# A change to a kernel

A Trainium2 kernel in raw Bass. Each change is traced through the code before it is run; then its result is given, and at the end why.

## The inputs

From the reference program:

~~~python
kernel_name = 'mk_metaformer_d2_conv_nchw256_r4_e6bd26'
~~~

The reference program's inputs, by name, type and shape:

~~~text
x: float32 [8, 64, 32, 32]
L0_conv_Wq: float32 [128, 64]
L0_conv_bq: float32 [128]
L0_conv_Wk: float32 [16, 64]
L0_conv_bk: float32 [16]
L0_conv_Wv: float32 [16, 64]
L0_conv_bv: float32 [16]
L0_conv_Wout: float32 [64, 128]
L0_conv_bout: float32 [64]
L0_ffn_Wr: float32 [64, 8]
L0_ffn_br: float32 [8]
L0_ffn_W1: float32 [8, 64, 128]
L0_ffn_b1: float32 [8, 128]
L0_ffn_W2: float32 [8, 128, 64]
L0_ffn_b2: float32 [8, 64]
L0_ffn_gamma: float32 [64]
L0_ffn_beta: float32 [64]
L1_conv_weight: float32 [64, 64, 3, 3]
L1_ffn_gate_w: float32 [64, 8]
L1_ffn_gate_b: float32 [8]
L1_ffn_W1: float32 [8, 64, 128]
L1_ffn_b1: float32 [8, 128]
L1_ffn_W2: float32 [8, 128, 64]
L1_ffn_b2: float32 [8, 64]
~~~

## The kernel

This version passes the check below. Parts that the changes do not touch are left out, as marked.

~~~python
from contextlib import ExitStack
import numpy as np
import concourse.bass as bass
from concourse import mybir
F32 = mybir.dt.float32
F32R = mybir.dt.float32r
I32 = mybir.dt.int32
ALU = mybir.AluOpType
ACT = mybir.ActivationFunctionType
X = mybir.AxisListType.X
B, C, H, W = 8, 64, 32, 32
S = H * W
P = 128
TILES = S // P
PAIRS = B // 2
HEADS, KD = 8, 16
E, F = 8, 128
UNITS = 4 * PAIRS
UT_ = 2
HALF = S // 2
# ... lines 21 to 23 left out
K_ID, K_CEN, K_IC, K_HEAD, K_REV, K_PAIR, K_HL = 0, 128, 256, 512, 520, 528, 530
# ... lines 25 to 27 left out
class Steps:
    def __init__(self, eng, sem, base):
        self.eng, self.sem, self.base, self.n = eng, sem, base, 0
    def done(self, instruction):
        instruction.then_inc(self.sem, 1)
        self.n += 1
    def wait(self):
        self.eng.wait_ge(self.sem, self.base + self.n)
# ... lines 36 to 52 left out
    vec=(
        "a_normalise+1 b_probs f_gated9-1 b_first f_gated10-1 b_second b_weights f_gated11-1 a_sum+2 f_gated12-1 "
        "f_gated13-1 a_ss0+2 f_gated14-1 f_gated15-1 a_zn+2 b_residual+1 b_centre+1 f_gated0 f_gated1 b_ss+1 "
        "a_residual+2 f_gated2 f_gated3 b_normalise+1 f_gated4 a_centre+2 f_gated5 f_gated6 a_ss1+2 b_logits+1 "
        "f_gated7 f_gated8"
    ).split(),
# ... lines 59 to 65 left out
ATTENTION_PLAN = dict(
    pool=(
        "qnorm0 rstd2_2-1 qnorm1 ulo2-1 rstd2_3-1 rstd1_0+1 ulo3-1 rstd1_1+1 rstd2_0 qnorm2 ulo0 rstd2_1 qnorm3 "
# ... lines 69 to 75 stand in the diff
    ).split(),
    vec=(
# ... lines 78 to 88 stand in the diff
    ).split(),
)
# ... lines 91 to 106 left out
        for par in range(2):
# ... lines 108 to 110 left out
def pair_periods(name, parts):
    parts, plan = dict(parts), ATTENTION_PLAN[name]
    assert sorted(parts) == sorted(name for name, _ in parts_of(plan))
    for p in range(-MOST_AHEAD, PAIRS + MOST_AHEAD):
        period(p, p % 2, plan, parts,
               lambda name, p, ahead: p + ahead == 0 or 0 < p + ahead < PAIRS and not name.startswith("set_"))
def largest(vec, steps, p, n, vals, rev, m, eq, rank, q, onehot):
# ... lines 118 to 129 left out
    steps.wait()
    steps.done(vec.tensor_tensor(onehot, rank, q.unsqueeze(2).broadcast_to(wide), ALU.is_equal))
def without(vec, steps, rest, first, probs):
    steps.wait()
    steps.done(vec.scalar_tensor_tensor(rest, first, -2.0, probs, ALU.mult, ALU.add))
def build(nc, x, consts, wqb, bq2, wkv, bkv, wout, bout2, wr, br, w1a, b1a, w2ta, b2ta, gammab, betab,
          wconv, wcs, gw, gbb, w1b, b1b, w2b, b2b, selb, out):
    ctx = ExitStack()
    with ctx:
        def sb(name, shape, dt=F32):
            return ctx.enter_context(nc.sbuf_tensor(name, shape, dt))
# ... lines 141 to 144 left out
        K = sb("K", [P, K_N])
        ident = K[:, K_ID:K_ID + P]
        cen = K[:, K_CEN:K_CEN + P]
        ic = K[:, K_IC:K_IC + 256]
# ... lines 149 to 153 left out
        ones_r = sb("ones_r", [C, P], F32R)
        ones = sb("ones", [E, P])
# ... lines 156 to 168 stand in the diff
        W1A = sb("W1A", [P, E, 2, F], F32R)
        B1A = sb("B1A", [F, E])
        HB = sb("HB", [F, 2, HALF])
        W2TA = HB[0:C, :, :].rearrange("p a (e f) -> p (a e) f", f=F)
        W2A = sb("W2A", [F, E, C])
        B2TA = sb("B2TA", [C, E])
        B2A = sb("B2A", [E, C])
        GAMMA = sb("GAMMA", [P, C])
        BETA = sb("BETA", [P, C])
# ... lines 178 to 193 left out
        XC = sb("XC", [P, PAIRS, S])
        T = sb("T", [P, B, TILES, C])
        U = sb("U", [P, B, TILES, C])
        UTR = sb("UTR", [P, B, S], F32R)
        XR = T[:, :, :, :].rearrange("p (q i) t c -> p q (i t c)", i=2)
# ... lines 199 to 204 left out
        XN = sb("XN", [P, 2, S])
# ... lines 206 to 224 left out
        pow_half = sb("pow_half", [P, 2 * TILES])
# ... lines 226 to 234 left out
        WI = sb("WI", [P, B, 4])
# ... lines 236 to 241 left out
        HA = XC[:, 0:2, :]
        ZA, SQA, ZN, ZG = (tiles(XN[:, k // 2, (k % 2) * HALF:(k % 2 + 1) * HALF]) for k in range(4))
        ssA = sb("ssA", [P, TILES])
        varA = sb("varA", [P, TILES])
# ... lines 246 to 251 stand in the diff
        VP = sb("VP", [P, 2, H + 2, W + 2], F32R)
        CV = sb("CV", [P, HALF])
# ... lines 254 to 267 left out
        CWT = CWTB[0:32, :].rearrange("p (k n) -> p k n", k=2)
        HG = XC[:, 2:4, :].rearrange("p a (k n) -> p (a k) n", k=2)
        ZC = QS[:, 1, :]
        OUT = W1stage[0:C, :, :].rearrange("p a n -> p (a n)")
# ... lines 272 to 283 stand in the diff
            "b_elo", "b_eT", "b_et", "b_gate", "b_lg", "b_exp", "b_top", "b_cw", "b_cwT", "b_cwt",
            "f_h", "f_gelu", "f_cw", "f_hg", "f_start", "f_w2", "f_out", "f_stored",
# ... lines 286 to 288 left out
        Q_BANK, QT_BANK, AT_BANK, UT_BANK = (2, 3), 4, (5, 6), 7
        A_BANK, B_BANK, V_BANK, H_BANK, CW_BANK, ACC_BANK = 0, 1, 2, (3, 4), (5, 6), 7
        def image(tile, b):
# ... lines 292 to 310 stand in the diff
                sp.dma_start(dst, src).then_inc(s["ld_ffn1"], 16)
            for dst, src, step, sig in ((WCstage, wconv, SET_W1A, "ld_conv"), (WCS, wcs, SET_SIGNS, "ld_conv"),
                                        (W1stage[:, :, :], w1b, SET_CONV, "ld_w1b"),
                                        (SELstage, selb, SET_W1B, "ld_sel")):
                sp.wait_ge(s["set_dve"], step)
                sp.dma_start(dst, src).then_inc(s[sig], 16)
            with sp.Fori(0, B) as b:
                sp.wait_ge(s["f_out"], b + 1)
                sp.dma_start(out[bass.ds(b, 1), :, :].rearrange("a c n -> c (a n)"), OUT).then_inc(s["f_stored"], 16)
# ... lines 320 to 326 stand in the diff
                pool.wait_ge(s[var_sem], k)
                pool.tensor_tensor(out_, var, pow_half[:, 0:n], ALU.pow).then_inc(s[rstd_sem], 1)
            def rstd1(h):
                def part(p, par):
                    cols = slice(h * TILES, (h + 1) * TILES)
                    rstd(var1[:, cols], rstd1_[:, cols], TILES, 2 * p + h + 1, "var1", "rstd1")
                return part
            def qnorm(g):
                def part(p, par):
                    n = 4 * p + g
                    pool.wait_ge(s["rqsum"], n + 1)
                    q = QS[:, n % 2, :].rearrange("p (g d) -> p g d", d=KD)
                    pool.tensor_tensor(q, q, rqsum[:, n % 2, :].unsqueeze(2).broadcast_to([P, 32, KD]), ALU.mult)\
                        .then_inc(s["qnorm"], 1)
                return part
            def rstd2_(g):
                def part(p, par):
                    n = 4 * p + g
                    rstd(var2[:, n % 2, :], rstd2[:, n % 2, :], 4, n + 1, "var2", "rstd2")
                return part
            def ulo(g):
                def part(p, par):
                    n, k = 4 * p + g, g % 2
# ... lines 350 to 369 stand in the diff
                                   B2A_b[:, bass.ds(b, 1), :].broadcast_to([P, TILES, C]),
                                   ALU.add).then_inc(s["u_biased"], 1)
# ... lines 372 to 378 left out
        def _(pe):
# ... lines 380 to 389 stand in the diff
                    ins.then_inc(s["centred"], 1)
                return part
            def xn_to_channels(h):
                def part(p, par):
                    pe.wait_ge(s["xn_tok"], 2 * p + h + 1)
                    for t in range(4 * h, 4 * h + 4):
                        ins = pe.transpose(SA[:, t * P:(t + 1) * P], XNT[:, t, :], ident)
                    ins.then_inc(s["xnT"], 1)
                return part
            def keys_values(h):
# ... lines 400 to 406 stand in the diff
            def kv_to_tokens(p, par):
                pe.wait_ge(s["kexp"], p + 1)
                for t in range(TILES):
                    ins = pe.transpose(SA[:, t * C:(t + 1) * C], KV[:, t * P:(t + 1) * P], ident[0:C, 0:C])
# ... lines 411 to 416 left out
            def context_turned(p, par):
                pe.wait_ge(s["z"], 2 * (p + 1))
                mm(ps[:, 0, 0:32], Z[:, :, :].rearrange("p h e -> p (h e)"), ident[0:32, 0:32], start=True, stop=True)\
                    .then_inc(s["ctxT"], 1)
            def context_out(p, par):
# ... lines 422 to 430 stand in the diff
                    n = 4 * p + g
# ... lines 432 to 447 stand in the diff
                def part(p, par):
                    n = 4 * p + g
                    pe.wait_ge(s["qnorm"], n + 1)
                    if n >= 1:
                        pe.wait_ge(s["qT"], n)
                    for r in range(4):
                        ins = pe.transpose(ps[:, QT_BANK, r * P:(r + 1) * P], QS[:, n % 2, r * P:(r + 1) * P], ident)
                    ins.then_inc(s["qT_ps"], 1)
                return part
            def residual(g):
                def part(p, par):
# ... lines 459 to 472 stand in the diff
            def attend(g):
# ... lines 474 to 483 left out
            def u_to_channels(g):
                def part(p, par):
                    n = 4 * p + g
                    pe.wait_ge(s["ulo"], n + 1)
                    if n >= 1:
                        pe.wait_ge(s["uT"], n)
                    for r in range(4):
                        ins = pe.transpose(ps[:, UT_BANK, r * P:(r + 1) * P].bitcast(F32R),
# ... lines 492 to 503 stand in the diff
                            ("context_out", context_out)]
# ... lines 505 to 507 left out
            pe.wait_ge(s["ld_ffn0"], LD_FFN0)
            pe.wait_ge(s["qT"], UNITS)
            pe.wait_ge(s["qsub"], UNITS)
            for e in range(E):
                ins = mm(ps[:, Q_BANK[0], e * C:(e + 1) * C], W2TA[:, e, :], ic[0:C, C:P], start=True, stop=True)
            ins.then_inc(s["set_w2"], 1)
            mm(ps[0:E, Q_BANK[1], 0:C], B2TA[:, :], ic[0:C, C:P], start=True, stop=True).then_inc(s["set_w2"], 1)
            rp = steps_of(pe, s["router_pe"])
            r_ps = ps[:, QT_BANK, :]
            pe.wait_ge(s["router_dve"], RD_U8)
            rp.done(mm(r_ps[0:E, 0:E], u8[:, :], WR[:, :], start=True, stop=True))
            pe.wait_ge(s["router_dve"], RD_P1)
            rp.done(mm(r_ps[0:E, 0:E], ones[:, 0:E], R[:, 1, :], start=True, stop=True))
            pe.wait_ge(s["router_dve"], RD_D2)
            rp.done(mm(ps[:, UT_BANK, 0:4 * B], ones[:, :], D2[:, :, :].rearrange("p b k -> p (b k)"),
                       start=True, stop=True))
            pe.wait_ge(s["router_dve"], RD_WD)
            rp.done(pe.transpose(r_ps[0:E, 0:E], R[:, 12, :], ident[0:E, 0:E]))
            pe.wait_ge(s["router_dve"], RD_WDT)
            pe.wait_ge(s["set_b2ev"], 1)
# ... lines 528 to 557 left out
                def part(b, par):
                    pe.wait_ge(s["a_vlo"], b + 1)
                    ge(pe, s["a_img"], 2 * b + h)
                    for j in range(4):
                        ins = pe.transpose(ps[:, V_BANK, j * P:(j + 1) * P].bitcast(F32R),
                                           VS[:, 4 * h + j].rearrange("p k c -> p (k c)"), ident_r[:, :])
                    ins.then_inc(s["a_vT"], 1)
# ... lines 565 to 585 left out
                def part(b, par):
                    pe.wait_ge(s["b_elo"], b + 1)
                    if h == 1:
                        pe.wait_ge(s["b_et"], 2 * b + 1)
                    for j in range(4):
                        ins = pe.transpose(ps[:, B_BANK, j * P:(j + 1) * P].bitcast(F32R),
                                           ES[:, 2 * j + h].rearrange("p k c -> p (k c)"), ident_r[:, :])
                    ins.then_inc(s["b_eT"], 1)
# ... lines 594 to 601 left out
                def part(b, par):
                    pe.wait_ge(s["b_cw"], 2 * (b + 1))
                    if h == 1:
                        pe.wait_ge(s["b_cwt"], 2 * b + 1)
                    for j in range(4):
                        ins = pe.transpose(ps[0:32, B_BANK, j * P:(j + 1) * P].bitcast(F32R),
                                           CWS[:, 4 * h + j].rearrange("p k e -> p (k e)"), ident_r[:, :])
                    ins.then_inc(s["b_cwT"], 1)
# ... lines 610 to 613 left out
                def part(b, par):
                    if m == 0:
                        pe.wait_ge(s["b_cwt"], 2 * (b + 1))
                    ge(pe, s["f_gelu"], 16 * b + m - 1)
                    for w in range(2):
                        ins = mm(ps[:, H_BANK[m % 2], :], W1B[:, e, w, :], ET[:, par, c * HALF:(c + 1) * HALF],
                                 start=(w == 0), stop=(w == 1))
                    ins.then_inc(s["f_h"], 1)
# ... lines 622 to 624 left out
                def part(b, par):
                    ge(pe, s["f_hg"], 16 * b + m - 1)
                    mm(ps[:, CW_BANK[m % 2], :], SEL[:, e, :], CWT[:, par, c * HALF:(c + 1) * HALF],
                       start=True, stop=True).then_inc(s["f_cw"], 1)
# ... lines 629 to 639 left out
                def part(b, par):
                    pe.wait_ge(s["f_hg"], 16 * b + 2 * e + 2)
                    for c in range(2):
                        ins = mm(acc[c * C:(c + 1) * C, :], W2B[:, e, :], HG[:, (2 * e + c) % 4, :],
                                 start=False, stop=(e == E - 1), skip_group_check=True)
                    ins.then_inc(s["f_w2"], 1)
                return part
            pe.wait_ge(s["set_dve"], SET_F1)
# ... lines 648 to 659 left out
        def _(vec):
            vr = vec.tensor_reduce
            tt = vec.tensor_tensor
            st = steps_of(vec, s["set_dve"])
            def split(hi, lo, whole):
# ... lines 665 to 685 stand in the diff
                split(W1A[:, :, 0, :], W1A[:, :, 1, :], W1stage[:, :, :])
                assert st.n == SET_W1A
            def set_conv(p, par):
                vec.wait_ge(s["ld_conv"], 16)
                st.done(vec.tensor_scalar(WCstage, WCstage, 0.0, 2.0, ALU.is_gt, ALU.mult))
                st.wait()
# ... lines 692 to 695 left out
                vec.wait_ge(s["ld_conv"], 32)
                st.done(vr(CSCALE[:, :], WCS, X, ALU.add, apply_absolute_value=True))
                st.wait()
                st.done(vec.tensor_scalar(CSCALE[:, :], CSCALE[:, :], 1.0 / (C * TAPS), None, ALU.mult))
                assert st.n == SET_CONV
            def set_layer1(p, par):
                vec.wait_ge(s["ld_w1b"], 16)
                split(W1B[:, :, 0, :], W1B[:, :, 1, :], W1stage[:, :, :])
                assert st.n == SET_W1B
                vec.wait_ge(s["ld_ffn1"], LD_FFN1)
                split(GW[:, 0, :], GW[:, 1, :], GWstage[:, :])
                split(B2hi[:, :], B2lo[:, :], B2stage[:, :])
                st.wait()
                vec.wait_ge(s["memsets"], 5)
                st.done(vec.tensor_scalar(B2lo[:, :], B2lo[:, :], hlmask[:, 1:2], None, ALU.mult))
                st.wait()
                st.done(vec.scalar_tensor_tensor(B2B[:, C:2 * C], f32(B2hi[:, :]), hlmask[:, 0:1], B2lo[:, :],
                                                 ALU.mult, ALU.add))
                vec.wait_ge(s["ld_sel"], 16)
                st.done(vec.tensor_copy(SEL[:, :, :], SELstage))
                assert st.n == SET_F1, st.n
            def variance(ss, var, eps, k, ss_sem, var_sem):
                vec.wait_ge(s[ss_sem], k)
# ... lines 719 to 725 stand in the diff
                return part
            def sum_squares1(h):
                def part(p, par):
                    vec.wait_ge(s["sq1"], 2 * p + h + 1)
                    cols = slice(h * TILES, (h + 1) * TILES)
                    vr(ss1[:, cols], SQ1[:, 4 * h:4 * h + 4, :].rearrange("p t (b c) -> p (t b) c", b=2), X, ALU.add)\
                        .then_inc(s["ss1"], 1)
                    variance(ss1[:, cols], var1[:, cols], LN_C_EPS, 2 * p + h + 1, "ss1", "var1")
                return part
            def normalise1(h):
                def part(p, par):
                    vec.wait_ge(s["rstd1"], 2 * p + h + 1)
                    tt(XNT[:, 4 * h:4 * h + 4, :].rearrange("p t (b c) -> p (t b) c", b=2), tiles(ps[:, h, :]),
                       rstd1_[:, h * TILES:(h + 1) * TILES].unsqueeze(2).broadcast_to([P, TILES, C]), ALU.mult)\
                        .then_inc(s["xn_tok"], 1)
# ... lines 741 to 744 left out
            def key_norm(p, par):
# ... lines 746 to 748 left out
                vec.tensor_scalar(r01[:, :], pairmask, rksum[:, 0:1], None, ALU.mult).then_inc(s["rk"], 1)
# ... lines 750 to 757 left out
            def block_diagonal(p, par):
# ... lines 759 to 763 left out
            def query_max(g):
                def part(p, par):
# ... lines 766 to 773 left out
                    tt(QS[:, n % 2, :].rearrange("p (g d) -> p g d", d=KD), q,
                       qmax[:, :].unsqueeze(2).broadcast_to([P, 32, KD]), ALU.subtract).then_inc(s["qsub"], 1)
# ... lines 776 to 786 left out
            def sum_squares2(g):
                def part(p, par):
                    n = 4 * p + g
                    vec.wait_ge(s["sq2"], n + 1)
                    vr(ss2[:, n % 2, :], SQ2[:, n % 2], X, ALU.add).then_inc(s["ss2"], 1)
                    variance(ss2[:, n % 2, :], var2[:, n % 2, :], LN_T_EPS, n + 1, "ss2", "var2")
                return part
            def normalise2(g):
                def part(p, par):
                    n, k = 4 * p + g, g % 2
                    a = ps[:, AT_BANK[k], :].rearrange("p (j b x c) -> p b j x c", j=UT_, b=2, x=2)
# ... lines 798 to 807 stand in the diff
                    vec.tensor_copy(US[:, k, :, 0, :].rearrange("p (j b) c -> p b j c", b=2),
                                    U[:, 2 * p:2 * p + 2, UT_ * g:UT_ * g + UT_, :]).then_inc(s["uhi"], 1)
                return part
# ... lines 811 to 817 stand in the diff
                             ("query_max", query_max), ("query_sum", query_sum), ("sum_squares2_", sum_squares2),
                             ("normalise2_", normalise2))])
            rd = steps_of(vec, s["router_dve"])
            vec.wait_ge(s["uT"], UNITS)
            rd.done(vr(u8[:, :], usum[:, :, :], X, ALU.add))
            assert rd.n == RD_U8
            vec.wait_ge(s["router_pe"], 1)
            rd.done(vec.scalar_tensor_tensor(R[:, 0, :], ps[0:E, QT_BANK, 0:E], 1.0 / S, BR[:, :], ALU.mult, ALU.add))
            def softmax(src, dst, m, a_step):
                rd.wait()
                rd.done(vr(RV[:, m], R[:, src, :], X, ALU.max, negate=True))
                vec.wait_ge(s["router_act"], a_step)
                rd.done(vec.reciprocal(RV[:, m + 2], RV[:, m + 1]))
                rd.wait()
# ... lines 832 to 834 left out
            vec.wait_ge(s["router_pe"], 2)
            rd.done(vec.tensor_scalar(R[:, 3, :], ps[0:E, QT_BANK, 0:E], float(S), CAPACITY, ALU.mult, ALU.max))
            rd.done(vec.tensor_scalar(R[:, 5, :], ps[0:E, QT_BANK, 0:E], float(S), CAPACITY, ALU.mult, ALU.is_gt))
            rd.wait()
            rd.done(vec.reciprocal(R[:, 4, :], R[:, 3, :]))
            rd.wait()
            rd.done(vec.tensor_scalar(R[:, 4, :], R[:, 4, :], CAPACITY, -1.0, ALU.mult, ALU.add))
            rd.wait()
# ... lines 843 to 892 left out
            def split_tokens(whole, parts, b, hi, lo, read):
                ge(vec, s[read], 2 * b)
                vec.tensor_copy(parts[:, :, 0, :], whole[:, :, :]).then_inc(s[hi], 1)
                vec.wait_ge(s[hi], b + 1)
                tt(parts[:, :, 1, :], whole[:, :, :], f32(parts[:, :, 0, :]), ALU.subtract).then_inc(s[lo], 1)
            def a_sum(b, par):
                vec.wait_ge(s["a_zT"], b + 1)
                vec.wait_ge(s["u_biased"], b + 1)
                tt(by_pairs(ZA), paired(ps[:, A_BANK, :]), by_pairs(image(U, b)), ALU.add).then_inc(s["a_z"], 1)
            def a_sum_squares(k):
                def part(b, par):
                    vec.wait_ge(s["a_sq"], 2 * b + k + 1)
                    vr(ssA[:, :], SQA[:, :, :], X, ALU.add).then_inc(s["a_ss"], 1)
                    variance(ssA[:, :], varA[:, :], (LN_T_EPS, LN_C_EPS)[k], 2 * b + k + 1, "a_ss", "a_var")
                return part
            def a_zn(b, par):
                vec.wait_ge(s["a_rstd"], 2 * b + 1)
                tt(ZN[:, :, :], ZA[:, :, :], bcast(rstdA[:, :]), ALU.mult).then_inc(s["a_zn"], 1)
                vec.wait_ge(s["a_zn"], b + 1)
# ... lines 912 to 918 stand in the diff
                vr(sumA[:, :], TA[:, :, :], X, ALU.add).then_inc(s["a_sum"], 1)
                vec.wait_ge(s["a_sum"], b + 1)
                vec.scalar_tensor_tensor(XA[:, :, :], bcast(sumA[:, :]), -1.0 / C, TA[:, :, :], ALU.mult, ALU.add)\
                    .then_inc(s["a_xc"], 1)
            def a_normalise(b, par):
                vec.wait_ge(s["a_rstd"], 2 * b + 2)
                tt(V[:, :, :], XA[:, :, :], bcast(rstdA[:, :]), ALU.mult).then_inc(s["a_v"], 1)
                vec.wait_ge(s["a_v"], b + 1)
                split_tokens(V, VS, b, "a_vhi", "a_vlo", "a_vT")
            def b_residual(b, par):
                vec.wait_ge(s["b_cvT"], b + 1)
                tt(TF[:, par], by_pairs(TA[:, :, :]), paired(ps[:, B_BANK, :]), ALU.add).then_inc(s["b_t"], 1)
            def b_centre(b, par):
                vec.wait_ge(s["b_t"], b + 1)
                vr(sumB[:, :], TF[:, par].rearrange("p j h c -> p (j h) c"), X, ALU.add).then_inc(s["b_sum"], 1)
# ... lines 934 to 937 left out
            def b_sum_squares(b, par):
                vec.wait_ge(s["b_sq"], b + 1)
                vr(ssB[:, :], SQB[:, :, :], X, ALU.add).then_inc(s["b_ss"], 1)
# ... lines 941 to 984 left out
            def f_gated(m):
                def part(b, par):
                    vec.wait_ge(s["f_gelu"], 16 * b + m + 1)
                    vec.wait_ge(s["f_cw"], 16 * b + m + 1)
                    ge(vec, s["f_w2"], 8 * b + m // 2 - 1)
                    tt(HG[:, m % 4, :], HB[:, m % 2, :], ps[:, CW_BANK[m % 2], :], ALU.mult).then_inc(s["f_hg"], 1)
# ... lines 991 to 999 left out
        def _(act):
            av = act.activation
            def square1(h):
                def part(p, par):
                    act.wait_ge(s["centred"], 2 * p + h + 1)
                    av(SQ1[:, 4 * h:4 * h + 4, :].rearrange("p t c -> p (t c)"), ps[:, h, :], ACT.Square)\
                        .then_inc(s["sq1"], 1)
                return part
            def channels1(h):
                def part(p, par):
# ... lines 1010 to 1016 stand in the diff
                    act.wait_ge(s["kv_ps"], 2 * p + h + 1)
                    if p >= 1:
                        act.wait_ge(s["kvT_ps"], p)
                    av(KV[:, h * HALF:(h + 1) * HALF], ps[0:C, h, :], ACT.Identity, bias=BKV[:, 0:1])\
                        .then_inc(s["kv"], 1)
# ... lines 1022 to 1026 left out
            def tokens_kv(p, par):
                act.wait_ge(s["kvT_ps"], p + 1)
                av(KVT[:, :, :].rearrange("p t c -> p (t c)"), SA[:, 0:TILES * C], ACT.Copy).then_inc(s["kvT"], 1)
            def outputs(p, par):
# ... lines 1031 to 1033 left out
                av(M[:, p % 2].rearrange("p i n -> p (i n)"), ps[:, 1, 0:2 * P], ACT.Copy).then_inc(s["m"], 1)
            def query_exp(g):
                def part(p, par):
                    n = 4 * p + g
                    act.wait_ge(s["qsub"], n + 1)
                    av(QS[:, n % 2, :], QS[:, n % 2, :], ACT.Exp).then_inc(s["qexp"], 1)
                return part
            def query_channels(g):
                def part(p, par):
                    n = 4 * p + g
                    act.wait_ge(s["qT_ps"], n + 1)
                    if n >= 2:
                        act.wait_ge(s["att"], n - 1)
                    av(QT[:, n % 2].rearrange("p r n -> p (r n)"), ps[:, QT_BANK, :], ACT.Copy).then_inc(s["qT"], 1)
                return part
            def residual(g):
                def part(p, par):
# ... lines 1051 to 1059 left out
                    ins.then_inc(s["t_res"], 1)
                return part
            def u_channels(g):
                def part(p, par):
                    n = 4 * p + g
                    act.wait_ge(s["uT_ps"], n + 1)
                    src = ps[:, UT_BANK, :].rearrange("p (j b n) -> p j b n", j=UT_, b=2)
                    for i in range(2):
                        ins = av(UTR[:, 2 * p + i, UT_ * g * P:UT_ * (g + 1) * P].rearrange("p (j n) -> p j n", n=P),
# ... lines 1069 to 1078 stand in the diff
                             ("query_exp", query_exp), ("query_channels", query_channels), ("residual", residual),
                             ("u_channels", u_channels))])
            act.wait_ge(s["set_w2"], 2)
            av(W2A[:, :, :].rearrange("p e c -> p (e c)"), ps[:, Q_BANK[0], :], ACT.Copy).then_inc(s["set_w2ev"], 1)
            av(B2A[:, :], ps[0:E, Q_BANK[1], 0:C], ACT.Copy).then_inc(s["set_b2ev"], 1)
            act.wait_ge(s["router_dve"], RD_MAX1)
            av(R[:, 1, :], R[:, 0, :], ACT.Exp, bias=RV[:, 0], accum_out=RV[:, 1]).then_inc(s["router_act"], 1)
            act.wait_ge(s["router_dve"], RD_MAX2)
            av(R[:, 7, :], R[:, 6, :], ACT.Exp, bias=RV[:, 3], accum_out=RV[:, 4]).then_inc(s["router_act"], 1)
            act.wait_ge(s["router_dve"], RD_DIFF)
            av(RV[:, 8], RV[:, 10], ACT.Exp, scale=-1.0).then_inc(s["router_act"], 1)
            av(gelu_table[:, :], R[:, 1, 0:1], ACT.Gelu)
            def a_select(b, par):
                ge(act, s["a_z_ps"], b)
                for k in range(2):
# ... lines 1094 to 1096 left out
                    av(W2S[:, k, :], W2A[:, bass.ds(e, 1), :].rearrange("p a c -> p (a c)"), ACT.Copy,
                       scale=WI[:, bass.ds(b, 1), k:k + 1].rearrange("p a k -> p (a k)")).then_inc(s["a_sel"], 1)
            def a_gelu(n):
                def part(b, par):
                    k, c = n // 2, n % 2
                    if n == 0:
                        act.wait_ge(s["a_sel"], 2 * (b + 1))
                    act.wait_ge(s["a_h"], 4 * b + n + 1)
                    av(HA[:, k, c * HALF:(c + 1) * HALF], ps[:, A_BANK, :], ACT.Gelu, bias=B1S[:, k:k + 1])\
                        .then_inc(s["a_gelu"], 1)
# ... lines 1107 to 1111 left out
                def part(b, par):
                    act.wait_ge(s[("a_z", "a_xc")[k]], b + 1)
                    av(SQA[:, :, :], (ZA, XA)[k][:, :, :], ACT.Square).then_inc(s["a_sq"], 1)
                return part
            def a_image(h):
                def part(b, par):
                    act.wait_ge(s["a_vT"], 2 * b + h + 1)
                    if h == 0:
                        ge(act, s["b_conv"], b - 1)
                    av(VP[:, par, h + 1:h + H:2, 1:W + 1],
                       ps[:, V_BANK, :].rearrange("p (y x) -> p y x", x=W), ACT.Copy).then_inc(s["a_img"], 1)
# ... lines 1123 to 1130 left out
                def part(b, par):
                    act.wait_ge(s["b_eT"], 2 * b + h + 1)
                    av(ET[:, par, h * HALF:(h + 1) * HALF], ps[:, B_BANK, :], ACT.Copy).then_inc(s["b_et"], 1)
# ... lines 1134 to 1138 left out
                def part(b, par):
                    act.wait_ge(s["b_cwT"], 2 * b + h + 1)
                    av(CWT[:, par, h * HALF:(h + 1) * HALF], ps[0:32, B_BANK, :], ACT.Copy)\
                        .then_inc(s["b_cwt"], 1)
                return part
            def f_gelu(m):
                def part(b, par):
                    act.wait_ge(s["f_h"], 16 * b + m + 1)
                    ge(act, s["f_hg"], 16 * b + m - 1)
                    av(HB[:, m % 2, :], ps[:, H_BANK[m % 2], :], ACT.Gelu, bias=B1B[:, m // 2:m // 2 + 1])\
                        .then_inc(s["f_gelu"], 1)
# ... lines 1150 to 1178 left out
def constants():
# ... lines 1180 to 1183 left out
    for i in range(2):
        rows = slice(i * C, (i + 1) * C)
# ... lines 1186 to 1197 left out
def kernel(**inputs):
# ... lines 1199 to 1206 left out
    for i in range(2):
        rows = slice(i * C, (i + 1) * C)
# ... lines 1209 to 1215 left out
    bout2 = np.zeros((C, C), np.float32)
# ... lines 1217 to 1220 left out
    arrays = dict(
        x=a["x"].reshape(B, C, S), consts=k, wqb=wqb, bq2=bq2, wkv=wkv, bkv=bkv, wout=a["L0_conv_Wout"],
        bout2=bout2, wr=twice(a["L0_ffn_Wr"]), br=np.tile(a["L0_ffn_br"], (B, 1)),
        w1a=twice(a["L0_ffn_W1"].transpose(1, 0, 2)), b1a=a["L0_ffn_b1"].T,
        w2ta=a["L0_ffn_W2"].transpose(2, 0, 1), b2ta=a["L0_ffn_b2"].T,
        gammab=np.tile(a["L0_ffn_gamma"], (P, 1)), betab=np.tile(a["L0_ffn_beta"], (P, 1)),
# ... lines 1227 to 1239 left out
~~~

## The check

Each version is built for the chip and then run in the instruction-level simulator with its race detector on. The run must end, and the outputs must be finite and agree with the reference within bounds. A version can fail by a data race, a semaphore race, a deadlock, NaN or inf, wrong values, a read of memory that it has not written, or a refusal by the build. The simulator fills memory that was never written with NaN and refuses most reads of bytes that still belong to an earlier tile. The race detector takes semaphore waits and drains, with what follows from them, as order. Queue order serves between TensorE's matmuls and transposes, except in the row-tile case below; on another engine it does not order a compute instruction's write after an earlier compute instruction's read, whatever the distance. It also counts as data races, when nothing orders them, two engines on one PSUM bank and 32-partition quadrant, reads included; two matmuls from different row tiles of one tiling mode into one bank and quadrant; and two Pool instructions in which different Q7 cores both read or both write the same 16 partitions, the cores being counted from each operand's start partition. A wait on an engine's compute instruction covers its earlier compute instructions. Most reads of SBUF or PSUM bytes last written under another tensor's name are refused, padding included.

## Change 1, to the kernel above

~~~diff
--- before.py
+++ after.py
@@ -69,7 +69,7 @@
         "ulo1"
     ).split(),
     pe=(
-        "set_outputs+1 residual0 attend0 q_to_channels1 residual1 u_to_channels2-1 xn_to_channels0+1 attend1 "
+        "set_fold+1 set_outputs+1 residual0 attend0 q_to_channels1 residual1 u_to_channels2-1 xn_to_channels0+1 attend1 "
         "queries0+1 xn_to_channels1+1 u_to_channels3-1 keys_values0+1 q_to_channels2 keys_values1+1 residual2 "
         "attend2 queries1+1 u_to_channels0 q_to_channels3 residual3 kv_to_tokens+1 queries2+1 context+1 "
         "queries3+1 context_turned+1 attend3 centre0+2 context_out+1 u_to_channels1 q_to_channels0+1 centre1+2"
@@ -78,11 +78,11 @@
         "sum_squares2_0 normalise1_1+1 query_max3 order_rows0+2 normalise2_0 set_bo+1 order_rows1+2 query_max0+1 "
         "sum_squares2_1 query_sum3 key_max+1 normalise2_1 query_max1+1 query_sum0+1 key_norm+1 sum_squares2_2 "
         "query_sum1+1 pick_context+1 normalise2_2 block_diagonal+1 set_layer0+1 set_layer1-1 set_conv "
-        "sum_squares2_3 sum_squares1_0+2 query_max2+1 normalise2_3 sum_squares1_1+2 normalise1_0+2 set_bq+2 "
+        "sum_squares2_3 sum_squares1_0+2 query_max2+1 normalise2_3 set_fold+2 sum_squares1_1+2 normalise1_0+2 "
         "query_sum2+1"
     ).split(),
     act=(
-        "channels1_1+1 query_channels2 keys_values0+1 keys_values1+1 u_channels3-1 residual2 query_exp0+1 "
+        "set_fold+1 channels1_1+1 query_channels2 keys_values0+1 keys_values1+1 u_channels3-1 residual2 query_exp0+1 "
         "key_exp+1 query_channels3 query_exp1+1 tokens_kv+1 set_outputs+1 square1_0+2 u_channels0 residual3 "
         "outputs+1 u_channels1 query_channels0+1 square1_1+2 query_exp2+1 residual0+1 query_channels1+1 "
         "channels1_0+2 u_channels2 residual1+1 query_exp3+1"
@@ -156,13 +156,16 @@
         WQB = sb("WQB", [P, 256])
         BQ2 = sb("BQ2", [C, P])
         CWTB = sb("CWTB", [C, 2 * S], F32R)
-        BQR = CWTB[:, 0:512]
+        row0 = sb("row0", [P, 1])
+        row0_64 = sb("row0_64", [P, 1])
+        other = sb("other", [P, 1])
+        row32 = sb("row32", [P, 1])
         WKV = sb("WKV", [P, C])
         BKV = sb("BKV", [C, 1])
         WOUT = sb("WOUT", [C, P])
         BOUT2 = sb("BOUT2", [C, C])
         WOC = sb("WOC", [P, P])
-        BOR = CWTB[:, 512:1024]
+        BOR = CWTB[:, 0:256]
         WR = sb("WR", [P, E])
         BR = sb("BR", [E, E])
         W1stage = sb("W1stage", [P, E, F])
@@ -246,6 +249,8 @@
         rstdA = sb("rstdA", [P, TILES])
         sumA = sb("sumA", [P, TILES])
         TA = sb("TA", [P, TILES, C])
+        FOLD = TA[:, 0:2, :].rearrange("p t c -> p (t c)")
+        BOB = TA[0:C, 2:4, :].rearrange("p t c -> p (t c)")
         XA = XNT[:, :, 0:C]
         V = XNT[:, :, C:P]
         VS = US[:, :, :, :, :].rearrange("p k r a c -> p (k r) a c")
@@ -272,12 +277,12 @@
         ps = ctx.enter_context(nc.psum_tensor("ps", [P, 8, HALF], F32))
         s = {name: sem(name) for name in (
             "ld_const", "ld_x0", "ld_x", "ld_att", "ld_ffn0", "ld_conv", "ld_ffn1", "ld_w1b", "ld_sel", "memsets", "set_dve", "set_w2",
-            "set_woc", "set_bo", "set_wocev", "set_w2ev", "set_b2ev",
+            "set_woc", "set_bo", "set_wocev", "set_w2ev", "set_b2ev", "set_fold", "set_folded",
             "x", "centred", "sq1", "ss1", "var1", "rstd1", "xn_tok", "xnT", "xn", "kv_ps", "kv", "kmax", "kexp",
             "rk", "kvT_ps", "kvT", "ctx", "z", "ctxT", "bd", "m_ps", "m",
             "q_ps", "qmax", "qsub", "qexp", "qsum", "rqsum", "qnorm", "qT_ps", "qT", "at_open", "att", "t_res", "sq2",
             "ss2", "var2", "rstd2", "u", "uhi", "ulo", "uT_ps", "uT",
-            "router_dve", "router_pe", "router_act", "u_biased", "t_beta",
+            "router_dve", "router_pe", "router_act", "u_biased",
             "a_sel", "a_h", "a_gelu", "a_z_ps", "a_zc", "a_zT", "a_z", "a_sq", "a_ss", "a_var", "a_rstd", "a_zn", "a_zg", "a_t",
             "a_sum", "a_xc", "a_v", "a_vhi", "a_vlo", "a_vT", "a_img",
             "b_conv", "b_cv", "b_cvT", "b_t", "b_sum", "b_xc", "b_sq", "b_ss", "b_var", "b_rstd", "b_en", "b_ehi",
@@ -292,19 +297,22 @@
             return tile[:, bass.ds(b, 1), :, :].rearrange("p a t c -> p (a t) c")
         def f32(ap):
             return ap.bitcast(F32)
-        SET_BQ, SET_BO, SET_W1A, SET_SIGNS, SET_CONV, SET_W1B, SET_F1 = 3, 5, 7, 9, 11, 13, 20
-        LD_ATT, LD_FFN0, LD_FFN1 = 6 * 16, 8 * 16, 5 * 16
+        SET_FOLD, SET_BO, SET_W1A, SET_SIGNS, SET_CONV, SET_W1B, SET_F1 = 6, 11, 13, 15, 17, 19, 26
+        LD_ATT, LD_FFN0, LD_FFN1 = 7 * 16, 7 * 16, 5 * 16
         @block.sync
         def _(sp):
             xp = x.rearrange("(q i) c n -> q (i c) n", i=2)
             sp.dma_start(K[:, :], consts).then_inc(s["ld_const"], 16)
             sp.dma_start(XR[:, 0, :], xp[0]).then_inc(s["ld_x0"], 16)
             for dst, src in ((WKV[:, :], wkv), (BKV[:, :], bkv), (WQB[:, :], wqb), (BQ2[:, :], bq2),
-                             (WOUT[:, :], wout), (BOUT2[:, :], bout2)):
+                             (WOUT[:, :], wout), (BOUT2[:, :], bout2), (BETA[:, :], betab)):
                 sp.dma_start(dst, src).then_inc(s["ld_att"], 16)
-            sp.dma_start(XR[:, 1:PAIRS, :], xp[1:PAIRS].rearrange("q p n -> p q n")).then_inc(s["ld_x"], 16)
+            for p in range(1, PAIRS):
+                for h in range(2):
+                    sp.dma_start(XC[:, p, h * HALF:(h + 1) * HALF].rearrange("p (y x) -> p y x", x=W),
+                                 xp[p].rearrange("p (y h x) -> p h y x", h=2, x=W)[:, h]).then_inc(s["ld_x"], 16)
             for dst, src in ((WR[:, :], wr), (BR[:, :], br), (W1stage[:, :, :], w1a), (B1A[:, :], b1a),
-                             (W2TA[:, :, :], w2ta), (B2TA[:, :], b2ta), (GAMMA[:, :], gammab), (BETA[:, :], betab)):
+                             (W2TA[:, :, :], w2ta), (B2TA[:, :], b2ta), (GAMMA[:, :], gammab)):
                 sp.dma_start(dst, src).then_inc(s["ld_ffn0"], 16)
             for dst, src in ((GWstage[:, :], gw), (GBB[:, :, :], gbb), (B1B[:, :], b1b),
                              (W2B[:, :, :], w2b), (B2stage[:, :], b2b)):
@@ -320,7 +328,7 @@
             sp.wait_ge(s["f_stored"], 16 * B)
         @block.gpsimd
         def _(pool):
-            for tile, value in ((pow_half[:, :], -0.5), (ones[:, :], 1.0), (f32(ones_r[:, :]), 1.0),
+            for tile, value in ((pow_half[:, :], -0.5), (ones[:, :], 1.0), (f32(ones_r[:, :]), 1.0 / HEADS),
                                 (f32(VP[:, :, :, :]), 0.0), (f32(B2B[:, :]), 0.0), (f32(WC[:, :, :, :]), 0.0)):
                 pool.memset(tile, value).then_inc(s["memsets"], 1)
             def rstd(var, out_, n, k, var_sem, rstd_sem):
@@ -350,20 +358,13 @@
                     pool.wait_ge(s["uhi"], n + 1)
                     hi = f32(US[:, k, :, 0, :]).rearrange("p (j b) c -> p b j c", b=2)
                     lo = US[:, k, :, 1, :].rearrange("p (j b) c -> p b j c", b=2)
-                    for i in range(2):
-                        ins = pool.tensor_tensor(lo[:, i], U[:, 2 * p + i, UT_ * g:UT_ * g + UT_, :], hi[:, i],
-                                                 ALU.subtract)
-                    ins.then_inc(s["ulo"], 1)
+                    pool.tensor_tensor(lo, U[:, 2 * p:2 * p + 2, UT_ * g:UT_ * g + UT_, :], hi, ALU.subtract)\
+                        .then_inc(s["ulo"], 1)
                 return part
             pool.wait_ge(s["memsets"], 1)
             pair_periods("pool", [(f"rstd1_{h}", rstd1(h)) for h in range(2)]
                          + [(f"{name}{g}", part(g)) for g in range(4)
                             for name, part in (("qnorm", qnorm), ("rstd2_", rstd2_), ("ulo", ulo))])
-            pool.wait_ge(s["ld_ffn0"], LD_FFN0)
-            pool.wait_ge(s["t_res"], UNITS)
-            with pool.Fori(0, B) as b:
-                pool.tensor_tensor(image(T, b), image(T, b), BETA[:, :].unsqueeze(1).broadcast_to([P, TILES, C]),
-                                   ALU.add).then_inc(s["t_beta"], 1)
             pool.wait_ge(s["router_dve"], RD_B2)
             with pool.Fori(0, B) as b:
                 pool.tensor_tensor(image(U, b), image(U, b),
@@ -380,10 +381,11 @@
             mm = pe.matmul
             def centre(h):
                 def part(p, par):
-                    pe.wait_ge(s["x"], 2 * p + h + 1)
                     if p == 0:
+                        pe.wait_ge(s["x"], h + 1)
                         pe.wait_ge(s["ld_const"], 16)
                     else:
+                        pe.wait_ge(s["ld_x"], 16 * 2 * p)
                         pe.wait_ge(s[("bd", "m")[h]], p)
                     for t in range(4 * h, 4 * h + 4):
                         ins = mm(SA[:, t * P:(t + 1) * P], XC[:, p, t * P:(t + 1) * P], cen, start=True, stop=True)
@@ -400,7 +402,7 @@
                 def part(p, par):
                     pe.wait_ge(s["xn"], 2 * p + h + 1)
                     if p == 0:
-                        pe.wait_ge(s["ld_att"], LD_ATT)
+                        pe.wait_ge(s["set_folded"], 2)
                     mm(ps[0:C, h, :], WKV[:, :], XN[:, p % 2, h * HALF:(h + 1) * HALF], start=True, stop=True)\
                         .then_inc(s["kv_ps"], 1)
                 return part
@@ -422,9 +424,12 @@
                 pe.wait_ge(s["bd"], p + 1)
                 if p == 0:
                     pe.wait_ge(s["set_wocev"], 1)
+                    pe.wait_ge(s["set_dve"], SET_BO)
+                    pe.wait_ge(s["memsets"], 3)
+                mm(ps[:, 1, 0:2 * P], ones_r[:, :], BOR, start=True, stop=False, skip_group_check=True)
                 for i in range(2):
                     ins = mm(ps[:, 1, i * P:(i + 1) * P], BD[:, i].rearrange("p h d -> p (h d)"), WOC[:, :],
-                             start=True, stop=True)
+                             start=False, stop=(i == 1), skip_group_check=True)
                 ins.then_inc(s["m_ps"], 1)
             def queries(g):
                 def part(p, par):
@@ -432,16 +437,13 @@
                     q = ps[:, Q_BANK[n % 2], :]
                     pe.wait_ge(s["xn"], 2 * p + g // 2 + 1)
                     if n == 0:
-                        pe.wait_ge(s["ld_att"], LD_ATT)
-                        pe.wait_ge(s["set_dve"], SET_BQ)
-                        pe.wait_ge(s["memsets"], 5)
+                        pe.wait_ge(s["set_folded"], 2)
                     if n >= 2:
                         pe.wait_ge(s["qsub"], n - 1)
-                    mm(q, ones_r[:, :], BQR, start=True, stop=False)
                     for j in range(UT_):
                         t = UT_ * g + j
                         ins = mm(q[:, j * 256:(j + 1) * 256], XN[:, p % 2, t * P:(t + 1) * P], WQB[:, :],
-                                 start=False, stop=(j == UT_ - 1))
+                                 start=True, stop=True)
                     ins.then_inc(s["q_ps"], 1)
                 return part
             def q_to_channels(g):
@@ -459,14 +461,13 @@
                     n = 4 * p + g
                     a = ps[:, AT_BANK[n % 2], :]
                     if n == 0:
-                        pe.wait_ge(s["set_dve"], SET_BO)
+                        pe.wait_ge(s["set_folded"], 2)
                         pe.wait_ge(s["set_wocev"], 1)
                     if n >= 2:
                         pe.wait_ge(s["u"], n - 1)
-                    mm(a, ones_r[:, :], BOR, start=True, stop=False, skip_group_check=True)
                     for j in range(UT_):
                         t = UT_ * g + j
-                        ins = mm(a[:, j * 256:(j + 1) * 256], XC[:, p, t * P:(t + 1) * P], ic, start=False, stop=False,
+                        ins = mm(a[:, j * 256:(j + 1) * 256], XC[:, p, t * P:(t + 1) * P], ic, start=(j == 0), stop=False,
                                  skip_group_check=True)
                     ins.then_inc(s["at_open"], 1)
                 return part
@@ -492,12 +493,17 @@
                                            US[:, n % 2, r].rearrange("p k c -> p (k c)"), ident_r[:, :])
                     ins.then_inc(s["uT_ps"], 1)
                 return part
+            def set_fold(p, par):
+                pe.wait_ge(s["set_dve"], SET_FOLD)
+                pe.wait_ge(s["ld_att"], LD_ATT)
+                mm(ps[:, 5, 0:256], FOLD, WQB[:, :], start=True, stop=True)
+                mm(ps[:, 5, 256:256 + C], FOLD, WKV[:, :], start=True, stop=True).then_inc(s["set_fold"], 1)
             def set_outputs(p, par):
                 pe.wait_ge(s["ld_const"], 16)
                 pe.wait_ge(s["ld_att"], LD_ATT)
                 mm(ps[:, 6, 0:P], WOUT[:, :], ic[0:C, 0:P], start=True, stop=True).then_inc(s["set_woc"], 1)
                 mm(ps[0:C, 7, 0:P], BOUT2[:, :], ic[0:C, 0:P], start=True, stop=True).then_inc(s["set_bo"], 1)
-            pair_periods("pe", [("set_outputs", set_outputs)] + [(f"{name}{h}", part(h)) for h in range(2) for name, part in (
+            pair_periods("pe", [("set_fold", set_fold), ("set_outputs", set_outputs)] + [(f"{name}{h}", part(h)) for h in range(2) for name, part in (
                                     ("centre", centre), ("xn_to_channels", xn_to_channels),
                                     ("keys_values", keys_values))]
                          + [("kv_to_tokens", kv_to_tokens), ("context", context), ("context_turned", context_turned),
@@ -665,21 +671,31 @@
                 st.done(vec.tensor_copy(hi, whole))
                 st.wait()
                 st.done(tt(lo, whole, f32(hi), ALU.subtract))
-            def bias_rows(rows, src):
-                view = rows.rearrange("p (k n) -> p k n", n=P)
-                src = src.unsqueeze(1).broadcast_to([C, 4, P])
-                st.done(vec.tensor_copy(view, src))
-                st.wait()
-                st.done(tt(view[32:C], src[32:C], f32(view[32:C]), ALU.subtract))
-            def set_bq(p, par):
+            def set_fold(p, par):
                 vec.wait_ge(s["ld_const"], 16)
                 st.done(vec.tensor_copy(ident_r[:, :], ident))
+                st.done(tt(row0[:, :], ident[:, 0:1], ident[:, C:C + 1], ALU.add))
+                st.wait()
+                st.done(vec.tensor_scalar(row0_64[:, :], row0[:, :], -float(C), None, ALU.mult))
+                st.done(vec.tensor_scalar(other[:, :], row0[:, :], -1.0, 1.0, ALU.mult, ALU.add))
+                st.done(tt(FOLD, ident, cen, ALU.subtract))
+                st.wait()
+                st.done(vec.scalar_tensor_tensor(FOLD, FOLD, row0_64[:, 0:1], ident, ALU.mult, ALU.add))
+                assert st.n == SET_FOLD
+            def set_bo(p, par):
+                st.done(tt(row32[:, :], ident[:, 0:1], ident[:, 32:33], ALU.add))
+                vec.wait_ge(s["set_bo"], 1)
                 vec.wait_ge(s["ld_att"], LD_ATT)
-                bias_rows(BQR, BQ2[:, :])
-                assert st.n == SET_BQ
-            def set_bo(p, par):
-                vec.wait_ge(s["set_bo"], 1)
-                bias_rows(BOR, ps[0:C, 7, 0:P])
+                st.done(vec.tensor_copy(BOB[:, C:P], ps[0:C, 7, C:P]))
+                st.wait()
+                st.done(vec.scalar_tensor_tensor(BOB[:, 0:C], BETA[0:C, :], row32[0:C, 0:1], ps[0:C, 7, 0:C],
+                                                 ALU.mult, ALU.add))
+                st.wait()
+                view = BOR.rearrange("p (k n) -> p k n", n=P)
+                both = BOB.unsqueeze(1).broadcast_to([C, 2, P])
+                st.done(vec.tensor_copy(view, both))
+                st.wait()
+                st.done(tt(view[32:C], both[32:C], f32(view[32:C]), ALU.subtract))
                 assert st.n == SET_BO
             def set_layer0(p, par):
                 vec.wait_ge(s["ld_ffn0"], LD_FFN0)
@@ -719,7 +735,9 @@
                 vec.tensor_scalar(var, ss, 1.0 / C, eps, ALU.mult, ALU.add).then_inc(s[var_sem], 1)
             def order_rows(h):
                 def part(p, par):
-                    vec.wait_ge(s["ld_x0" if p == 0 else "ld_x"], 16)
+                    if p > 0:
+                        return
+                    vec.wait_ge(s["ld_x0"], 16)
                     vec.tensor_copy(XC[:, p, h * HALF:(h + 1) * HALF].rearrange("p (y x) -> p y x", x=W),
                                     XR[:, p, :].rearrange("p (y h x) -> p h y x", h=2, x=W)[:, h])\
                         .then_inc(s["x"], 1)
@@ -798,10 +816,8 @@
                     r = rstd2[:, k, :].rearrange("p (j b) -> p b j", b=2)
                     vec.wait_ge(s["rstd2"], n + 1)
                     vec.wait_ge(s["t_res"], n + 1)
-                    for i in range(2):
-                        ins = tt(U[:, 2 * p + i, UT_ * g:UT_ * g + UT_, :], a[:, i, :, 1, :],
-                                 r[:, i].unsqueeze(2).broadcast_to([P, UT_, C]), ALU.mult)
-                    ins.then_inc(s["u"], 1)
+                    tt(U[:, 2 * p:2 * p + 2, UT_ * g:UT_ * g + UT_, :], a[:, :, :, 1, :],
+                       r.unsqueeze(3).broadcast_to([P, 2, UT_, C]), ALU.mult).then_inc(s["u"], 1)
                     vec.wait_ge(s["u"], n + 1)
                     if n >= 2:
                         vec.wait_ge(s["uT_ps"], n - 1)
@@ -811,7 +827,7 @@
             pair_periods("vec", [(f"{name}{h}", part(h)) for h in range(2) for name, part in (
                                      ("order_rows", order_rows), ("sum_squares1_", sum_squares1), ("normalise1_", normalise1))]
                          + [("key_max", key_max), ("key_norm", key_norm), ("pick_context", pick_context),
-                            ("block_diagonal", block_diagonal), ("set_bq", set_bq), ("set_bo", set_bo),
+                            ("block_diagonal", block_diagonal), ("set_fold", set_fold), ("set_bo", set_bo),
                             ("set_layer0", set_layer0), ("set_conv", set_conv),
                             ("set_layer1", set_layer1)]
                          + [(f"{name}{g}", part(g)) for g in range(4) for name, part in (
@@ -912,7 +928,6 @@
                 tt(ZG, ZN, GAMMA[:, :].unsqueeze(1).broadcast_to([P, TILES, C]), ALU.mult).then_inc(s["a_zg"], 1)
             def a_residual(b, par):
                 vec.wait_ge(s["a_zg"], b + 1)
-                vec.wait_ge(s["t_beta"], b + 1)
                 tt(TA[:, :, :], image(T, b), ZG[:, :, :], ALU.add).then_inc(s["a_t"], 1)
             def a_centre(b, par):
                 vec.wait_ge(s["a_t"], b + 1)
@@ -1010,7 +1025,10 @@
                     act.wait_ge(s["xnT"], 2 * p + h + 1)
                     if p >= 2:
                         act.wait_ge(s["q_ps"], 4 * (p - 2) + 2 * h + 2)
-                    av(XN[:, p % 2, h * HALF:(h + 1) * HALF], ps[:, h, :], ACT.Copy).then_inc(s["xn"], 1)
+                    if p == 0:
+                        act.wait_ge(s["set_dve"], SET_FOLD)
+                    av(XN[:, p % 2, h * HALF:(h + 1) * HALF], ps[:, h, :], ACT.Identity, bias=row0[:, 0:1],
+                       scale=other[:, 0:1]).then_inc(s["xn"], 1)
                 return part
             def keys_values(h):
                 def part(p, par):
@@ -1069,10 +1087,17 @@
                                  src[:, :, i, :], ACT.Copy, accum_out=usum[:, 2 * p + i, g:g + 1])
                     ins.then_inc(s["uT"], 1)
                 return part
+            def set_fold(p, par):
+                act.wait_ge(s["set_fold"], 1)
+                av(WQB[:, :], ps[:, 5, 0:256], ACT.Copy)
+                av(WKV[:, :], ps[:, 5, 256:256 + C], ACT.Copy).then_inc(s["set_folded"], 1)
+                act.wait_ge(s["set_folded"], 1)
+                av(WQB[0:1, 0:P], BQ2[0:1, :], ACT.Copy)
+                av(WQB[C:C + 1, P:2 * P], BQ2[0:1, :], ACT.Copy).then_inc(s["set_folded"], 1)
             def set_outputs(p, par):
                 act.wait_ge(s["set_woc"], 1)
                 av(WOC[:, :], ps[:, 6, 0:P], ACT.Copy).then_inc(s["set_wocev"], 1)
-            pair_periods("act", [("set_outputs", set_outputs)] + [(f"{name}{h}", part(h)) for h in range(2) for name, part in (
+            pair_periods("act", [("set_fold", set_fold), ("set_outputs", set_outputs)] + [(f"{name}{h}", part(h)) for h in range(2) for name, part in (
                                      ("square1_", square1), ("channels1_", channels1), ("keys_values", keys_values))]
                          + [("key_exp", key_exp), ("tokens_kv", tokens_kv), ("outputs", outputs)]
                          + [(f"{name}{g}", part(g)) for g in range(4) for name, part in (
~~~

### Trace

1. The hunks in order:
 - Plans: `set_fold+1` is added for PE and ACT, `set_fold+2` for the Vector engine, and `set_bq+2` goes.
 - Buffers: new `row0`, `row0_64`, `other` and `row32`. `BQR` goes, and `BOR` shrinks to `CWTB[:, 0:256]`.
 - Aliases: `FOLD` and `BOB` lie in `TA`.
 - Semaphores: `set_fold` and `set_folded` are added, `t_beta` is removed.
 - Constants: the `SET_*` values and the `LD_ATT` and `LD_FFN0` totals change.
 - Sync loads: `betab` moves to `ld_att`. `ld_x` becomes six DMAs straight into `XC`.
 - Pool: `ones_r` becomes 1/8, `ulo` becomes one instruction, and the beta loop goes.
 - PE: new waits in `centre`, `keys_values` and `queries`; bias matmul moved to `context_out`; new start flags in `residual`; new `set_fold` in bank 5.
 - Vector: `set_fold`, `set_bo`, `order_rows` only for p = 0, `normalise2` merged, `t_beta` wait dropped.
 - ACT: `channels1` gets bias and scale; new `set_fold`.

2. Step counts on `set_dve`. `set_fold` has done calls for ident_r, row0, row0_64, other, the FOLD subtract and the FOLD multiply-add: 6 = SET_FOLD. `set_bo` has row32, the BOB copy, the BOB sum, the view copy and the low part: 11 = SET_BO. A split adds two, giving 13 = SET_W1A. The later constants all move by the same +6. `ld_att` has seven DMAs, 112; `ld_ffn0` has seven, 112. The counts agree.

3. Do the new parts deadlock? In period -2 the Vector engine runs `set_fold+2`, before `sum_squares1_1+2` and `normalise1_0+2`. ACT's `channels1_0+2` waits SET_FOLD in that period, which nothing later has to supply. In period -1 PE starts with `set_fold+1` and `set_outputs+1`, ACT with `set_fold+1`. PE's `queries0+1` and `keys_values0+1` wait `set_folded` 2, which ACT's `set_fold+1` supplies after PE's `set_fold` increment. `set_bo+1` needs PE's `set_outputs+1`, already issued, and `context_out+1` needs SET_BO late in the period. No cycle shows in the printed plans.

4. Is the fold right arithmetically? `row0` is 1 on partitions 0 and 64. If `cen` is the per-image identity minus 1/64 (its defining lines are left out), FOLD rows 0 and 64 become identity minus ones over the block. FOLD transposed times WQB then gives W[m] - W[0], with row 0 zero. Centred channels sum to zero, so the product is preserved. `channels1` makes `XN` rows 0 and 64 equal 1, and WQB rows 0 and 64 receive the query bias. Folded WKV row 0 is zero, so its separate bias BKV still serves. The values hold.

5. Who orders WQB? PE reads it, increments `set_fold`, and ACT overwrites it only after that. The row writes follow `act.wait_ge(s["set_folded"], 1)`, whose increment covers the earlier WQB copy. Consumers wait 2. PE waited `ld_att` 112, so BQ2 is also in place for ACT by transitivity. Bank 5 is first reused by `residual` at n = 0, after `set_folded` 2. Closed.

6. Bias in `context_out`: `mm(ps[:, 1, 0:2 * P], ones_r[:, :], BOR, start=True, stop=False, ...)` writes all 256 columns, and the two products then accumulate with start False. Normalised queries sum to 1 per head, 8 in all, and 1/8 in `ones_r` restores the bias once. SET_BO and memsets 3 are awaited at p = 0. Beta enters the first 64 columns only, leaving the centred half alone.

7. `residual` with `start=(j == 0)`: the first matmul clears the bits of the whole bank, as the Trainium skill's PSUM page describes. The j = 1 matmul finds clear bits in columns 256 to 511 and overwrites. `attend` then accumulates. Bank 7, read by `set_bo`, is next written by `u_to_channels0`, after `ulo`, after `uhi`, whose wait covers the Vector engine's earlier instructions. Closed.

8. Operands: `normalise2` has shape [128, 2, 2, 64] with one PSUM tensor. The BOB sum has one SBUF tensor, one PSUM tensor and a pointer scalar, all starting at partition 0. `ulo` is SBUF only, with the same starts throughout. BETA is loaded before `set_bo` through `ld_att`. TA is rewritten under its own name, long after the fold readers. These are legal by the printed lines.

9. The `ld_x` loads: `for p in range(1, PAIRS): for h in range(2): sp.dma_start(XC[:, p, ...], ...).then_inc(s["ld_x"], 16)`. PAIRS is 4, so six DMAs are issued back to back with no wait between them, for a final 96. The reader is `pe.wait_ge(s["ld_x"], 16 * 2 * p)`: 32 for p = 1, 64 for p = 2, 96 for p = 3. Can increments of other DMAs meet the 32? The Trainium skill's DMA page says that a semaphore counts up to 16 independently finishing engines, and that completion is not FIFO per issuing engine. Two DMAs in flight on one semaphore can therefore pass a wait with the earlier one unfinished.

10. Numbers for that: DMA 1 may stand at 15, DMA 2 at 15, and DMA 3 (pair 2) add 2, making 32 with pair 1 incomplete. Does anything hold DMA 3 back until PE has passed its wait? The loop contains no `sp.wait_ge`, and the loads before it are not gated either. Does another wait protect `centre` at p = 1? The other branch waits only on `bd` or `m`, which concern pair 0. The `x` wait, which formerly followed the Vector copy behind one whole `ld_x` DMA, is now taken only for p = 0, and `order_rows` returns early for p > 0. Nothing closes it. The wait at p = 3, at the full 96, is sound.

11. By contrast, `ld_conv` also has a partial wait of 16, but its second DMA waits `set_dve` SET_SIGNS, a Vector step counted after `vec.wait_ge(s["ld_conv"], 16)`. `ld_att` and `ld_ffn0` are awaited at full totals. The partial waits on `ld_x` stand alone in having several ungated DMAs behind them.

12. Weighing: arithmetic, PSUM order and plans hold in the printed lines. The fault is structural: the wait for 32 can be met by different sets of increments, whatever the schedule of the compute engines. The unordered read of `XC` follows from it, but the ambiguous wait is the cause and is met first. The forecast is a semaphore race on `ld_x`. The doubt left is whether the detector counts DMAs of one queue as ordered.

Verdict before the run: it fails with a semaphore race (chance of passing: 17 in 100).

### Result

The version failed with a semaphore race.

~~~text
SemaphoreRace: PE (I-384) waits for semaphore $102 ld_x >= 32, which can be met by SP (I-61) (incremented it to 16), SP (I-62) (incremented it to 32) and also by SP (I-65) (incremented it to 80), SP (I-66) (incremented it to 96): on hardware the wait may pass after either.
~~~

## Trying a fix

Steps 9 and 10 found this fault. In the message, PE (I-384) is the pair 1 `centre` wait for 32; SP (I-61) and (I-62) are its two loads, and (I-65) and (I-66) are pair 3's. Each pair needs its own semaphore, awaited at its full 32.

~~~diff
--- before.py
+++ after.py
@@ -277,5 +277,5 @@
         ps = ctx.enter_context(nc.psum_tensor("ps", [P, 8, HALF], F32))
         s = {name: sem(name) for name in (
-            "ld_const", "ld_x0", "ld_x", "ld_att", "ld_ffn0", "ld_conv", "ld_ffn1", "ld_w1b", "ld_sel", "memsets", "set_dve", "set_w2",
+            "ld_const", "ld_x0", "ld_x1", "ld_x2", "ld_x3", "ld_att", "ld_ffn0", "ld_conv", "ld_ffn1", "ld_w1b", "ld_sel", "memsets", "set_dve", "set_w2",
             "set_woc", "set_bo", "set_wocev", "set_w2ev", "set_b2ev", "set_fold", "set_folded",
             "x", "centred", "sq1", "ss1", "var1", "rstd1", "xn_tok", "xnT", "xn", "kv_ps", "kv", "kmax", "kexp",
@@ -311,5 +311,5 @@
                 for h in range(2):
                     sp.dma_start(XC[:, p, h * HALF:(h + 1) * HALF].rearrange("p (y x) -> p y x", x=W),
-                                 xp[p].rearrange("p (y h x) -> p h y x", h=2, x=W)[:, h]).then_inc(s["ld_x"], 16)
+                                 xp[p].rearrange("p (y h x) -> p h y x", h=2, x=W)[:, h]).then_inc(s[f"ld_x{p}"], 16)
             for dst, src in ((WR[:, :], wr), (BR[:, :], br), (W1stage[:, :, :], w1a), (B1A[:, :], b1a),
                              (W2TA[:, :, :], w2ta), (B2TA[:, :], b2ta), (GAMMA[:, :], gammab)):
@@ -386,5 +386,5 @@
                         pe.wait_ge(s["ld_const"], 16)
                     else:
-                        pe.wait_ge(s["ld_x"], 16 * 2 * p)
+                        pe.wait_ge(s[f"ld_x{p}"], 32)
                         pe.wait_ge(s[("bd", "m")[h]], p)
                     for t in range(4 * h, 4 * h + 4):
~~~

Each of `ld_x1`, `ld_x2` and `ld_x3` now receives exactly two increments of 16, so a wait for 32 can be met only when both halves of that pair have landed. The patch adds two semaphores net, and a left-out line that still names `ld_x` would break the build, which is unlikely. The larger risk is a later fault in the fold or the bias rows that the first stop hid; steps 4 to 8 find none there. Chance of passing: 84 in 100.

The patched version passed the check.

The pass confirms that a wait for each pair's full 32 on `ld_x1`, `ld_x2` or `ld_x3` removes the race, and shows no second fault behind it; the patched version was not run on a chip. The patch cures the fault. Separate semaphores are one cure and not the only one: a wait for the full 96 on one `ld_x` would also be unambiguous, but pair 1 would then wait for the loads of pairs 2 and 3. The patch keeps the direct loads into `XC` and all six DMAs in flight, and costs two more semaphores. No left-out line named `ld_x` in a way that broke the build.

## Why change 1 failed

The deciding rule is on the Trainium skill's DMA page: completion is not FIFO per issuing engine, and two DMAs in flight on one semaphore can fill each other's count. Before the change, one DMA carried pairs 1 to 3, `order_rows` waited for its full 16, and `centre` waited on `x` behind that copy.

The fault is real on a chip: `centre` could multiply columns of `XC` that have not landed; the DMA page reports stale reads seen on trn2 from such sharing. This kernel on a chip: not run.

The trace in hindsight. Steps 9 and 10 decided it: the ungated loop, the partial wait of 32, and no other wait in `centre` that covers pair 1. Step 10's count of 15 + 15 + 2 = 32 holds. Step 11 holds by the printed lines: four ungated DMAs stand behind the partial wait of 32 and two behind that of 64, and no other printed load wait is both partial and ungated. Step 4 rested on the left-out lines that define `cen`. The result settles step 12's doubt for this wait: the detector does not take the increments of these DMAs, issued from one queue, as ordered. The fold arithmetic and the plans are borne out by the patched version, which keeps them.

To carry over. When several DMAs signal one semaphore, as after one load is split, check for each wait that every DMA it does not count is ordered after that wait or after the completion of the DMAs it counts. Otherwise the count does not say which have landed, and the wait must be for the full total or each group needs its own semaphore.
